# A change to a kernel

A Trainium2 kernel in Tile for eight cores. Each change is traced through the code before it is run; then its result is given, and at the end why.

## The inputs

From the reference program:

~~~python
kernel_name = 'mk_audio_tower_d1_tok_audfeat1024_r4_b59509'
~~~

The reference program's inputs, by name, type and shape, before any split over the cores:

~~~text
x: bfloat16 [64, 1, 750]
L0_tok_w1: bfloat16 [32, 1, 15]
L0_tok_b1: bfloat16 [32]
L0_tok_w2: bfloat16 [64, 32, 7]
L0_tok_b2: bfloat16 [64]
L0_tok_w3: bfloat16 [256, 64, 9]
L0_tok_b3: bfloat16 [256]
L0_tok_w4: bfloat16 [256, 8, 3]
L0_tok_b4: bfloat16 [256]
L0_tok_w5: bfloat16 [256, 256, 1]
L0_tok_b5: bfloat16 [256]
L0_tok_rope_freqs: bfloat16 [8]
L0_tok_norm_w: bfloat16 [256]
L0_attn_w_qkv: bfloat16 [256, 3072]
L0_attn_w_out: bfloat16 [1024, 256]
L0_attn_b_out: bfloat16 [256]
L0_attn_ln_gamma: bfloat16 [256]
L0_attn_ln_beta: bfloat16 [256]
L0_ffn_Wg: bfloat16 [256, 8]
L0_ffn_W1: bfloat16 [8, 256, 512]
L0_ffn_W2: bfloat16 [8, 512, 256]
~~~

## The kernel

This version passes the check below.

~~~python
import numpy as np
import ml_dtypes
import concourse.bass as bass
import concourse.tile as tile
from concourse import mybir
BF = mybir.dt.bfloat16
F32 = mybir.dt.float32
ACT = mybir.ActivationFunctionType
ALU = mybir.AluOpType
AX = mybir.AxisListType
CORES = ("core_a", "core_b", "hbm")
def input_shard_spec():
    return {"x": (CORES, None, None)}
def _consts():
    p = np.arange(128)
    gmask = (p[:, None] % 32) // 8 == np.arange(32)[None, :] // 8
    onehot = (p[:, None] % 16) // 2 == np.arange(8)[None, :]
    iota = np.tile(np.arange(8), (128, 1))
    sgn = np.tile(np.where(p % 2 == 0, 1, -1)[:, None], (1, 2))
    return np.concatenate([gmask, onehot, iota, sgn], 1).astype(ml_dtypes.bfloat16)
def kernel(tc, ins, outs):
    ET = mybir.EngineType
    with tc.manual_schedule(engines={ET.SP, ET.Activation, ET.DVE, ET.PE, ET.Pool}):
        _body(tc, ins, outs)
def _body(tc, ins, outs):
    nc = tc.nc
    V, S, G, T = nc.vector, nc.scalar, nc.gpsimd, nc.tensor
    out = outs[0]
    c1_d = nc.inline_tensor(_consts(), name="c1_d")
    def dap(name, offset, ap):
        return bass.AP(tensor=ins[name][:].tensor, offset=offset, ap=ap)
    def bc(ap, axis, n):
        a = [list(v) for v in ap.ap]
        a.insert(axis, [0, n])
        return bass.AP(tensor=ap.tensor, offset=ap.offset, ap=a)
    def bcol(ap):
        return bass.AP(tensor=ap.tensor, offset=ap.offset, ap=[list(ap.ap[0]), [0, 128]])
    with tc.sbuf_pool(name="sb", bufs=1) as sb:
        pools = []
        def push(name):
            pools.append(tc.psum_pool(name=name, bufs=1))
            pools.append(pools[-1].__enter__())
        def pop():
            pools.pop()
            pools.pop().__exit__(None, None, None)
        def t_(shape, dt, name):
            return sb.tile(shape, dt, name=name)
        def pt(name, dt=F32, bufs=4):
            return pools[-1].tile([128, 512 if dt == F32 else 1024], dt, name=name, tag="p", bufs=bufs)
        def pa(name, dt=F32, pool=1):
            return pools[pool].tile([128, 4, 512 if dt == F32 else 1024], dt, name=name, tag="A", bufs=1)
        def p8(name, dt=F32):
            return pt(name, dt, 8)
        fl = lambda x: x[:].rearrange("p a b -> p (a b)")
        f2 = lambda x: x.rearrange("p m n -> p (m n)")
        def warm(tile_, n):
            for o in range(0, n, tile_.shape[-1]):
                w = min(n - o, tile_.shape[-1])
                T.matmul(tile_[:, 0:w].rearrange("p (a n) -> p a n", n=128), lhsT=I, rhs=bc(I, 1, w // 128), start=True, stop=True, skip_group_check=True)
        frow = t_([128, 8], BF, "frow")
        xs = t_([8, 840], BF, "xs")
        w1p = t_([32, 64], BF, "w1p")
        w2n = t_([64, 32, 7], BF, "w2n")
        w3n = t_([128, 2, 64, 9], BF, "w3n")
        w3r = t_([128, 9, 64], BF, "w3r")
        w3a = [t_([128, 2, 128], BF, f"w3a{m}") for m in range(2)]
        w3b = [t_([128, 3, 128], BF, f"w3b{m}") for m in range(2)]
        z64 = t_([128, 64], BF, "z64")
        w4T = t_([128, 6, 128], BF, "w4T")
        w4n = t_([128, 2, 8, 3], BF, "w4n")
        w5n = t_([128, 2, 256], BF, "w5n")
        c1 = t_([128, 50], BF, "c1")
        sel = t_([128, 40], BF, "sel")
        pswap_t = t_([128, 128], BF, "pswap_t")
        masks = t_([128, 208], BF, "masks")
        vr = t_([128, 128], BF, "vr")
        vr2 = t_([128, 128], BF, "vr2")
        vr3 = t_([128, 128], BF, "vr3")
        brow1 = t_([128, 128], BF, "brow1")
        brow2 = t_([128, 128], BF, "brow2")
        vb = t_([128, 128], BF, "vb")
        nwp = t_([128, 2], BF, "nwp")
        gb = t_([128, 3, 2], BF, "gb")
        wg = t_([128, 2, 8], BF, "wg")
        wout = t_([128, 8, 256], BF, "wout")
        wqk = t_([128, 2, 2048], BF, "wqk")
        wvv = t_([128, 2, 1024], BF, "wvv")
        w1s = t_([128, 8, 2, 512], BF, "w1s")
        w2s = t_([128, 7, 4, 256], BF, "w2s")
        w2l = [t_([128, 2, 256], BF, f"w2l{i}") for i in range(2)]
        pswap, maskA, maskB = pswap_t[:], masks[:, 0:128], masks[:, 128:208]
        gmask, onehot, iota8, sgn = c1[:, 0:32], c1[:, 32:40], c1[0:40, 40:48], c1[:, 48:49]
        It = t_([128, 128], BF, "It")
        I = It[:]
        bmt = t_([128, 200], BF, "bmt")
        bm = bmt[:]
        onesA = t_([128, 128], BF, "onesA")
        onesB = t_([128, 128], BF, "onesB")
        onesN = t_([128, 128], BF, "onesN")
        one1 = t_([128, 32], BF, "one1")
        h2s = t_([128, 30, 8], BF, "h2s")
        h3p = t_([128, 2, 2, 7, 4], BF, "h3p")
        n1T = t_([128, 2, 2, 32], BF, "n1T")
        E = t_([128, 2, 8, 32], BF, "E")
        w2c = t_([128, 256], BF, "w2c")
        eps = t_([128, 4], F32, "eps")
        tc_ = t_([128, 2, 5, 8], F32, "tc_")
        ld, gd, ad = nc.sync.dma_start, G.dma_start, S.dma_start
        def vec_ld(q, v, i, nm_):
            q(out=v[2 * i:2 * i + 2, :], in_=dap(nm_, 0, [[128, 2], [1, 128]]))
        def row(v, r, n):
            return v[:], bc(I[:, r:r + 1], 2, n)[:, 0, :]
        S.preload_act_table_set("trig_and_small")
        V.memset(It[:], 1.0)
        V.memset(w1p[:], 0.0)
        V.memset(xs[:, 0:32], 0.0)
        V.memset(xs[:, 780:840], 0.0)
        V.memset(brow1[:], 0.0)
        V.memset(brow1[32:33, 0:96], -1.0e4)
        V.memset(brow1[64:65, 32:128], -1.0e4)
        V.memset(brow2[:], 0.0)
        V.memset(vr[:], 0.0)
        V.memset(vr3[:], 0.0)
        V.memset(vb[:], 0.0)
        wq = ins["L0_attn_w_qkv"]
        ld(out=frow[:], in_=dap("L0_tok_rope_freqs", 0, [[0, 128], [1, 8]]))
        ld(out=xs[:, 31:781], in_=ins["x"][:, 0, :])
        gd(out=w1p[:, 24:39], in_=ins["L0_tok_w1"][:, 0, :])
        ld(out=w3n[:], in_=ins["L0_tok_w3"][:, :, :].rearrange("(m p) c t -> p m c t", p=128))
        ld(out=brow1[0:1, :].rearrange("o (r c) -> o r c", r=4), in_=dap("L0_tok_b1", 0, [[0, 1], [0, 4], [1, 32]]))
        gd(out=w2n[:], in_=ins["L0_tok_w2"][:, :, :])
        G.affine_select(out=It[:], in_=It[:], pattern=[[-1, 128]], compare_op=ALU.is_equal, fill=0.0, base=0, channel_multiplier=1)
        gd(out=brow2[0:1, :].rearrange("o (r c) -> o r c", r=2), in_=dap("L0_tok_b2", 0, [[0, 1], [0, 2], [1, 64]]))
        vec_ld(gd, vr, 0, "L0_tok_norm_w")
        vec_ld(gd, vr3, 0, "L0_tok_b3")
        vec_ld(gd, vb, 0, "L0_tok_b4")
        ld(out=wqk[:, 0, 0:1024], in_=wq[0:128, 0:1024])
        V.memset(vr2[:], 0.0)
        ld(out=c1[:], in_=c1_d[:, :])
        ld(out=w4n[:], in_=ins["L0_tok_w4"][:, :, :].rearrange("(m p) c t -> p m c t", p=128))
        ld(out=wqk[:, 0, 1024:2048], in_=wq[0:128, 1024:2048])
        vec_ld(ld, vb, 1, "L0_tok_b5")
        ld(out=w5n[:], in_=ins["L0_tok_w5"][:, :, 0].rearrange("(m p) c -> p m c", p=128))
        ld(out=wout[:], in_=ins["L0_attn_w_out"][:, :].rearrange("(c p) n -> p c n", p=128))
        ld(out=wqk[:, 1], in_=wq[128:256, 0:2048])
        for i, nm_ in enumerate(("L0_attn_ln_gamma", "L0_attn_ln_beta", "L0_attn_b_out")):
            vec_ld(ld, vr2, i, nm_)
        ld(out=wg[:], in_=ins["L0_ffn_Wg"][:, :].rearrange("(k p) e -> p k e", p=128))
        ld(out=wvv[:], in_=wq[:, 2048:3072].rearrange("(k p) n -> p k n", p=128))
        for i in range(4):
            ld(out=w1s[:, 2 * i:2 * i + 2], in_=ins["L0_ffn_W1"][2 * i:2 * i + 2, :, :].rearrange("e (k p) n -> p e k n", p=128))
        for i, n in ((0, 2), (2, 2), (4, 2), (6, 1)):
            ld(out=w2s[:, i:i + n], in_=ins["L0_ffn_W2"][i:i + n, :, :].rearrange("e (k p) n -> p e k n", p=128))
        for i in range(2):
            ld(out=w2l[i][:], in_=ins["L0_ffn_W2"][7, 256 * i:256 * i + 256, :].rearrange("(k p) n -> p k n", p=128))
        xT = t_([128, 200], BF, "xT")
        w1T = t_([128, 128], BF, "w1T")
        V.memset(bm, 0.0)
        V.memset(bmt[0:1, :], 1.0)
        V.memset(bmt[32:33, 0:8], 1.0)
        V.memset(bmt[64:65, 192:200], 1.0)
        V.memset(xT[:], 0.0)
        V.memset(w1T[:], 0.0)
        for k in range(2):
            for t in range(5):
                V.memset(tc_[:, k, t, :], float(t / (2 * np.pi * (k + 1))))
        V.memset(z64[:], 0.0)
        V.memset(h3p[:], 0.0)
        zt = t_([128, 80], F32, "zt")
        zr = t_([128, 80], F32, "zr")
        sn = t_([128, 10, 8], F32, "sn")
        V.tensor_tensor(out=zt[:].rearrange("p (a f) -> p a f", f=8), in0=tc_[:].rearrange("p k t f -> p (k t) f"), in1=bc(frow[:], 1, 10), op=ALU.mult)
        V.tensor_scalar(out=zr[:], in0=zt[:], scalar1=12582912.0, scalar2=-12582912.0, op0=ALU.add, op1=ALU.add)
        V.tensor_tensor(out=zr[:], in0=zt[:], in1=zr[:], op=ALU.subtract)
        V.memset(w2c[:], 0.0)
        V.memset(h2s[:], 0.0)
        V.memset(w4T[:], 0.0)
        S.activation(out=sn[:].rearrange("p a f -> p (a f)"), in_=zr[:], func=ACT.Sin, scale=6.283185)
        S.preload_act_table_set("gelu_and_others")
        push("ps0")
        w3p = w3n[:, 0].rearrange("p c t -> p t c")
        w2p = w2n[:].rearrange("m c t -> m t c")
        w3f = w3r[:].rearrange("p t c -> p (t c)")
        pX = p8("pX", BF)
        for g in range(25):
            T.transpose(pX[0:39, 8 * g:8 * g + 8], xs[:, 32 * g:32 * g + 39], I[0:8, 0:8])
        V.tensor_copy(out=xT[0:39, :], in_=pX[0:39, 0:200])
        pW = p8("pW", BF)
        for j in range(4):
            T.transpose(pW[0:39, 32 * j:32 * j + 32], w1p[:, 24 - 8 * j:63 - 8 * j], I[0:32, 0:32])
        V.tensor_copy(out=w1T[0:39, :], in_=pW[0:39, 0:128])
        V.memset(n1T[:], 0.0)
        V.memset(E[:].rearrange("p h a n -> p (h a n)"), 0.0)
        G.tensor_copy(out=w3r[:], in_=w3n[:, 1].rearrange("p c t -> p t c"))
        sw = lambda x: x.rearrange("p (n two) -> p n two", two=2)
        for k in range(2):
            G.tensor_copy(out=sw(pswap)[:, :, k], in_=sw(I)[:, :, 1 - k])
        G.memset(masks[:], 0.0)
        G.tensor_copy(out=masks[0:4, 0:128].rearrange("p (r b) -> p r b", b=4), in_=bc(I[0:4, 0:4], 1, 32))
        G.tensor_scalar(out=masks[0:4, 128:208], in0=masks[0:4, 0:80], scalar1=-1.0, scalar2=1.0e30, op0=ALU.add, op1=ALU.mult)
        p1 = p8("p1")
        pB0 = [p8("pB0a", BF), p8("pB0b", BF)]
        pW2_ = p8("pW2_", BF)
        p2 = p8("p2")
        def t0(a, k):
            T.transpose(pB0[a // 2][64 * k:64 * k + 64, a % 2 * 128:a % 2 * 128 + 128], w3p[:, 2 * a + k, :], I)
        T.matmul(p1[:, 0:200], lhsT=brow1[:], rhs=bm, start=True, stop=False)
        T.matmul(p1[:, 0:200], lhsT=w1T[:], rhs=xT[:], start=False, stop=True)
        for k in range(7):
            o = 64 if k < 4 else 0
            T.transpose(pW2_[32 * (k % 4):32 * (k % 4) + 32, o:o + 64], w2p[:, k, :], I[0:64, 0:64])
        T.transpose(pW2_[96:128, 0:64], z64[0:64, 0:32], I[0:64, 0:64])
        V.tensor_copy(out=w2c[:, 64:192], in_=pW2_[:, 0:128])
        h1 = t_([128, 25, 8], BF, "h1")
        S.activation(out=fl(h1), in_=p1[:, 0:200], func=ACT.Gelu)
        for a in range(2):
            for k in range(2):
                t0(a, k)
        S.copy(out=fl(w3a[0]), in_=pB0[0][:, 0:256])
        T.matmul(p2[:, 0:184], lhsT=brow2[:], rhs=bm[:, 0:184], start=True, stop=False)
        for i, o in enumerate((128, 64, 0)):
            T.matmul(p2[:, 0:184], lhsT=w2c[:, o:o + 128], rhs=h1[:, i:i + 23, :].rearrange("p u b -> p (u b)"), start=False, stop=i == 2)
        S.activation(out=h2s[:, 4:27, :].rearrange("p u b -> p (u b)"), in_=p2[:, 0:184], func=ACT.Gelu)
        pN = p8("pN")
        T.matmul(pN[:, 0:2], lhsT=vr[:], rhs=I[:, 0:2], start=True, stop=True)
        for a in range(2, 4):
            for k in range(2):
                t0(a, k)
        T.transpose(pB0[1][0:64, 256:384], w3p[:, 8, :], I)
        T.transpose(pB0[1][64:128, 256:384], z64[:], I)
        S.copy(out=fl(w3b[0]), in_=pB0[1][:, 0:384])
        cf = t_([128, 10, 8], F32, "cf")
        cs = t_([128, 10], F32, "cs")
        cq = t_([128, 5], F32, "cq")
        nwq = t_([128, 2], F32, "nwq")
        nwf = t_([128, 2], F32, "nwf")
        cA = t_([128, 2, 2, 5, 4], BF, "cA")
        sB = t_([128, 2, 2, 5, 4], BF, "sB")
        pB1 = [p8("pB1a", BF), p8("pB1b", BF)]
        for a in range(4):
            T.transpose(pB1[a // 2][:, a % 2 * 128:a % 2 * 128 + 128], w3f[:, 128 * a:128 * a + 128], I)
        T.transpose(pB1[1][0:64, 256:384], w3f[:, 512:576], I)
        T.transpose(pB1[1][64:128, 256:384], z64[:], I)
        w4b = t_([128, 2, 3, 32], BF, "w4b")
        w4c = t_([128, 6, 32], BF, "w4c")
        for m in range(2):
            V.tensor_tensor(
                out=w4b[:, m].rearrange("p t (g i) -> p t g i", i=8), in0=bc(w4n[:, m].rearrange("p c t -> p t c"), 2, 4),
                in1=bc(gmask.rearrange("p (g i) -> p g i", i=8), 1, 3), op=ALU.mult)
        V.tensor_tensor(out=cf[:], in0=sn[:], in1=bc(onehot, 1, 10), op=ALU.mult)
        V.transpose(w4c[:].rearrange("p a n -> p (a n)"), w4b[:].rearrange("p m t n -> p (m t n)"))
        V.tensor_reduce(out=cs[:], in_=cf[:], axis=AX.X, op=ALU.add)
        V.tensor_copy(out=nwf[:], in_=pN[:, 0:2])
        V.scalar_tensor_tensor(out=cq[:], in0=cs[:, 5:10], scalar=-2.0, in1=cs[:, 5:10], op0=ALU.mult, op1=ALU.mult)
        V.tensor_copy(out=nwp[:], in_=nwf[:])
        V.tensor_scalar(out=cq[:], in0=cq[:], scalar1=1.0, scalar2=None, op0=ALU.add)
        def w4_out(q):
            V.tensor_copy(out=w4T[32 * q:32 * q + 32, :, 32 * q:32 * q + 32], in_=w4c[32 * q:32 * q + 32, :, :])
        V.tensor_copy(out=fl(w3a[1]), in_=pB1[0][:, 0:256])
        V.tensor_copy(out=fl(w3b[1]), in_=pB1[1][:, 0:384])
        w4_out(0)
        w4_out(1)
        w4_out(2)
        w4_out(3)
        w5T = t_([128, 2, 256], BF, "w5T")
        pB3 = [p8(f"pB3{k}", BF) for k in range(2)]
        def t5(k, copy):
            for m in range(2):
                T.transpose(pB3[k][:, m * 128:m * 128 + 128], w5n[:, m, 128 * k:128 * k + 128], I)
            copy(out=w5T[:, k, :], in_=pB3[k][:, 0:256])
        p3 = p8("p3")
        p4 = p8("p4")
        pN2 = p8("pN2")
        h2v = h2s[:].rearrange("p q (h b) -> p q h b", h=2)
        for m in range(2):
            T.matmul(p3[:, 40 * m:40 * m + 40], *row(vr3, m, 40), start=m == 0, stop=False, skip_group_check=True)
        T.matmul(pN2[:, 0:2], lhsT=pswap, rhs=nwp[:], start=True, stop=True)
        for m in range(2):
            if m:
                warm(p4, 128)
            o = p3[:, 40 * m:40 * m + 40].rearrange("p (h v b) -> p h v b", h=2, v=5)
            for a in range(4):
                r = h2v[:, 2 * a:2 * a + 21:5, :, :].rearrange("p q h b -> p h q b")
                T.matmul(o, lhsT=(w3a, w3b)[a // 2][m][:, a % 2, :], rhs=r, start=False, stop=False, skip_group_check=True)
            r = h2v[:, 8:29:5, :, :].rearrange("p q h b -> p h q b")
            T.matmul(o, lhsT=w3b[m][:, 2, :], rhs=r, start=False, stop=True, skip_group_check=True)
        h3f = h3p[:].rearrange("p m h v b -> p m h (v b)")
        S.activation(out=h3f[:, :, :, 4:24], in_=p3[:, 0:80].rearrange("p (m h n) -> p m h n", m=2, h=2), func=ACT.Gelu)
        t5(0, S.copy)
        ex4 = lambda a: bc(bc(a, 2, 4), 1, 2)
        t5(1, V.tensor_copy)
        V.tensor_scalar(out=nwq[:], in0=pN2[:, 0:2], scalar1=sgn, scalar2=None, op0=ALU.mult)
        for m in range(2):
            V.tensor_scalar(out=cA[:, m], in0=ex4(cq[:]), scalar1=nwf[:, m:m + 1], scalar2=None, op0=ALU.mult)
        for m in range(2):
            V.tensor_scalar(out=sB[:, m], in0=ex4(cs[:, 0:5]), scalar1=nwq[:, m:m + 1], scalar2=None, op0=ALU.mult)
        cAf = cA[:].rearrange("p m h t b -> p (m h t b)")
        sBf = sB[:].rearrange("p m h t b -> p (m h t b)")
        G.memset(onesA[:], 1.0 / 256)
        G.memset(onesB[:], 1.0e-5 / 256)
        G.memset(onesN[:], -1.0 / 256)
        for i, v in enumerate((1.0e-13, 1.0e-8, 1.0e-6, 1.0e-5)):
            G.memset(eps[:, i:i + 1], v)
        G.memset(one1[:], 1.0)
        G.memset(sel[:], 0.0)
        for g in range(4):
            h = g % 2
            G.tensor_copy(out=sel[32 * g:32 * g + 20, 20 * h:20 * h + 20], in_=I[32 * g:32 * g + 20, 32 * g:32 * g + 20])
        wt = [wout[:]]
        for n in (128, 64, 32, 16):
            nx = t_([128, 8, n], F32, f"wt{n}")
            G.tensor_tensor(out=nx[:], in0=wt[-1][:, :, 0:n], in1=wt[-1][:, :, n:2 * n], op=ALU.add)
            wt.append(nx[:])
        for m in range(2):
            T.matmul(p4[:, 40 * m:40 * m + 40], *row(vb, m, 40), start=m == 0, stop=False, skip_group_check=True)
        for m in range(2):
            o = p4[:, 40 * m:40 * m + 40]
            for k in range(3):
                T.matmul(o.rearrange("p (h n) -> p h n", h=2), lhsT=w4T[:, 3 * m + k, :], rhs=h3f[:, m, :, 4 * k:4 * k + 20], start=False, stop=k == 2, skip_group_check=True)
        h4 = t_([128, 2, 40], BF, "h4")
        S.activation(out=fl(h4), in_=p4[:, 0:80], func=ACT.Gelu)
        p5 = p8("p5")
        warm(p5, 384)
        for m in range(2):
            T.matmul(p5[:, 40 * m:40 * m + 40], *row(vb, 2 + m, 40), start=m == 0, stop=False, skip_group_check=True)
        for m in range(2):
            o = p5[:, 40 * m:40 * m + 40]
            for k in range(2):
                T.matmul(o, lhsT=w5T[:, k, 128 * m:128 * m + 128], rhs=h4[:, k, :], start=False, stop=k == 1, skip_group_check=True)
        h5 = t_([128, 2, 40], BF, "h5")
        S.activation(out=f2(h5[:]), in_=p5[:, 0:80], func=ACT.Gelu)
        S.preload_act_table_set("natural_log_exp_and_others")
        pop()
        push("psA")
        push("ps1")
        hA = t_([128, 2, 40], BF, "hA")
        hB = t_([128, 2, 40], BF, "hB")
        sq5 = t_([128, 2, 40], BF, "sq5")
        sqc = t_([128, 2, 40], BF, "sqc")
        cenb = t_([128, 2, 40], BF, "cenb")
        ms = t_([128, 8], F32, "ms")
        wbn = t_([128, 8], BF, "wbn")
        V.tensor_tensor(out=f2(hA[:]), in0=f2(h5[:]), in1=cAf, op=ALU.mult)
        V.tensor_tensor(out=f2(hB[:]), in0=f2(h5[:]), in1=sBf, op=ALU.mult)
        V.tensor_tensor(out=f2(sq5[:]), in0=f2(h5[:]), in1=f2(h5[:]), op=ALU.mult)
        pq = [pt("pq0"), pt("pq1")]
        pH = pt("pH")
        pS2 = pt("pS2")
        pS = pa("pS")[:, 0, :]
        warm(pH, 512)
        cenp = pH[:, 0:80].rearrange("p (m n) -> p m n", m=2)
        hup = pS2[:, 120:200].rearrange("p (m n) -> p m n", m=2)
        for i, (st, hx) in enumerate(((I, hA), (pswap, hB))):
            T.matmul(cenp, lhsT=st, rhs=hx[:], start=i == 0, stop=False)
            for k in range(2):
                T.matmul(cenp, lhsT=onesN[:], rhs=bc(hx[:, k, :], 1, 2), start=False, stop=i == 1 and k == 1)
        V.tensor_copy(out=f2(cenb[:]), in_=pH[:, 0:80])
        V.tensor_tensor(out=f2(sqc[:]), in0=f2(cenb[:]), in1=f2(cenb[:]), op=ALU.mult)
        for m in range(2):
            T.matmul(pS[:, 0:40], lhsT=onesB[:], rhs=sq5[:, m, :], start=m == 0, stop=False)
        def proj(b, cs_):
            for c in cs_:
                for w in range(2):
                    col = 1024 * w + 128 * (4 * b + c)
                    for k in range(2):
                        T.matmul(pq[b][:, (2 * c + w) * 40:(2 * c + w) * 40 + 40], lhsT=wqk[:, k, col:col + 128], rhs=cenb[:, k, :], start=k == 0, stop=k == 1)
        proj(0, range(2))
        for m in range(2):
            T.matmul(pS[:, 0:40], lhsT=onesA[:], rhs=sqc[:, m, :], start=False, stop=m == 1)
        proj(0, range(2, 4))
        proj(1, range(4))
        for m in range(2):
            T.matmul(pS2[:, 40:80], lhsT=onesA[:], rhs=sq5[:, m, :], start=m == 0, stop=m == 1)
        T.matmul(pS2[:, 104:110], lhsT=vr2[:], rhs=I[:, 0:6], start=True, stop=True)
        T.matmul(hup, lhsT=I, rhs=hA[:], start=True, stop=False)
        T.matmul(hup, lhsT=pswap, rhs=hB[:], start=False, stop=True)
        g1 = t_([128, 40], F32, "g1")
        r1 = t_([128, 40], F32, "r1")
        S.activation(out=g1[:], in_=pS[:, 0:40], func=ACT.Ln, bias=eps[:, 0:1])
        qk = t_([128, 8, 2, 40], BF, "qk")
        pqv = [p[:, 0:320].rearrange("p (c w n) -> p c w n", w=2, n=40) for p in pq]
        S.copy(out=qk[:, 0:4, 0, :], in_=pqv[0][:, :, 0, :])
        S.activation(out=g1[:], in_=g1[:], func=ACT.Exp, scale=-0.5)
        S.copy(out=qk[:, 4:8, 0, :], in_=pqv[1][:, :, 0, :])
        S.activation(out=r1[:], in_=pS2[:, 40:80], func=ACT.Ln, bias=eps[:, 1:2])
        S.activation(out=r1[:], in_=r1[:], func=ACT.Exp, scale=-0.5)
        dg = t_([128, 2, 128], BF, "dg")
        gng = t_([128, 2], BF, "gng")
        for b in range(2):
            V.tensor_tensor(out=qk[:, 4 * b:4 * b + 4, 1, :], in0=pqv[b][:, :, 1, :], in1=bc(g1[:], 1, 4), op=ALU.mult)
        V.tensor_tensor(out=n1T[:, :, :, 0:20], in0=cenb[:].rearrange("p m (h n) -> p m h n", h=2), in1=bc(g1[:].rearrange("p (h n) -> p h n", h=2), 1, 2), op=ALU.mult)
        V.tensor_copy(out=gb[:].rearrange("p a b -> p (a b)"), in_=pS2[:, 104:110])
        g1c = t_([128, 1], F32, "g1c")
        gj = t_([128, 40], F32, "gj")
        V.scalar_tensor_tensor(out=gj[:], in0=g1[:], scalar=float(32 ** -0.5), in1=sel[:], op0=ALU.mult, op1=ALU.mult, accum_out=g1c[:])
        btc = t_([128, 2], F32, "btc")
        hr = t_([128, 2, 40], F32, "hr")
        hcr = t_([128, 2, 40], F32, "hcr")
        hrb = t_([128, 2, 40], F32, "hrb")
        hrc = t_([128, 2, 40], F32, "hrc")
        pS4 = pa("pS4")
        for j in range(4):
            T.matmul(pS4[:, j, 0:80], lhsT=maskA, rhs=maskB, start=True, stop=False, skip_group_check=True)
        for c in range(8):
            c2i, x = c // 2, c % 2
            for half in range(2):
                g = 2 * x + half
                for j in range(4):
                    T.matmul(
                        pS4[32 * g:32 * g + 20, j, 20 * c2i:20 * c2i + 20],
                        lhsT=qk[32 * j:32 * j + 32, c, 0, 20 * half:20 * half + 20],
                        rhs=qk[32 * j:32 * j + 32, c, 1, 20 * half:20 * half + 20],
                        start=False, stop=True, skip_group_check=True, tile_position=(32 * j, 32 * g),
                    )
        wv = wvv[:].rearrange("p k (c x n) -> p k c x n", c=4, x=2)
        pV = pt("pV")
        for x in range(2):
            for k in range(2):
                T.matmul(pV[64 * x:64 * x + 64, :], lhsT=n1T[:, k].rearrange("p h n -> p (h n)"), rhs=wv[:, k, :, x, :], start=k == 0, stop=k == 1)
        for m in range(2):
            T.matmul(pS2[:, 112:113], lhsT=onesA[:], rhs=gb[:, 1, m:m + 1], start=False, stop=m == 1, skip_group_check=True)
        pD = pt("pD")
        warm(pD, 2048)
        S4v = pS4[:, :, 0:80].rearrange("p j (c n) -> p j c n", c=4)
        mx = t_([128, 2, 4, 2], F32, "mx")
        sc = t_([128, 2, 8, 20], F32, "sc")
        PT = t_([128, 2, 8, 32], BF, "PT")
        vs = [t_([128, 256], BF, f"vs{hf}") for hf in range(2)]
        sh = lambda hf: S4v[:, :, 2 * hf:2 * hf + 2, :]
        for hf in range(2):
            V.tensor_reduce(out=mx[:, hf], in_=sh(hf), axis=AX.X, op=ALU.max)
        for hf in range(2):
            V.tensor_tensor(out=sc[:, hf].rearrange("p (j c) n -> p j c n", j=4), in0=sh(hf), in1=bc(mx[:, hf], 3, 20), op=ALU.subtract)
            S.activation(out=E[:, hf, :, 0:20], in_=sc[:, hf], func=ACT.Exp, scale=g1c[:, 0:1])
        for hf in range(2):
            S.copy(out=vs[hf][:], in_=pV[:, 256 * hf:256 * hf + 256])
        V.tensor_tensor(out=hcr[:], in0=cenp, in1=bc(r1[:], 1, 2), op=ALU.mult)
        V.tensor_tensor(out=hr[:], in0=hup, in1=bc(r1[:], 1, 2), op=ALU.mult)
        V.tensor_tensor(out=btc[:], in0=gb[:, 1, :], in1=bc(pS2[:, 112:113], 1, 2)[:, :, 0], op=ALU.subtract)
        for hf in range(2):
            V.transpose(PT[:, hf].rearrange("p a n -> p (a n)"), E[:, hf].rearrange("p a n -> p (a n)"))
        V.tensor_reduce(out=ms[:], in_=wt[-1], axis=AX.X, op=ALU.add)
        V.tensor_scalar(out=wbn[:], in0=ms[:], scalar1=-1.0 / 256, scalar2=None, op0=ALU.mult)
        G.tensor_tensor(out=hrc[:], in0=hcr[:], in1=bc(btc[:], 2, 40), op=ALU.add)
        G.tensor_tensor(out=hrb[:], in0=hr[:], in1=bc(gb[:, 1, :], 2, 40), op=ALU.add)
        pop()
        push("psB")
        pO = [pa("pO0"), pa("pO1", pool=3)]
        rec = [t_([128, 4, 40], F32, f"rec{hf}") for hf in range(2)]
        oT = [t_([128, 4, 40], BF, f"oT{hf}") for hf in range(2)]
        for hf in range(2):
            for j in range(4):
                for g in range(4):
                    T.matmul(
                        pO[hf][32 * j:32 * j + 32, g, 0:40].rearrange("p (c n) -> p c n", c=2),
                        lhsT=one1[32 * g:32 * g + 20, :], rhs=PT[32 * g:32 * g + 20, hf, 2 * j:2 * j + 2, 0:20],
                        start=True, stop=True, skip_group_check=True, tile_position=(32 * g, 32 * j),
                    )
            for j in range(4):
                for g in range(4):
                    for c in range(2):
                        T.matmul(
                            pO[hf][32 * j:32 * j + 32, g, 40 + 20 * c:60 + 20 * c],
                            lhsT=vs[hf][32 * g:32 * g + 20, 128 * c + 32 * j:128 * c + 32 * j + 32], rhs=PT[32 * g:32 * g + 20, hf, 2 * j + c, 0:20],
                            start=True, stop=True, skip_group_check=True, tile_position=(32 * g, 32 * j),
                        )
        for hf in range(2):
            S.activation(out=rec[hf][:], in_=pO[hf][:, :, 0:40], func=ACT.Ln)
            S.activation(out=rec[hf][:], in_=rec[hf][:], func=ACT.Exp, scale=-1.0)
            V.tensor_tensor(out=oT[hf][:], in0=pO[hf][:, :, 40:80], in1=rec[hf][:], op=ALU.mult)
        for m in range(2):
            V.tensor_scalar(out=dg[:, m, :], in0=I, scalar1=gb[:, 0, m:m + 1], scalar2=None, op0=ALU.mult)
        V.tensor_scalar(out=gng[:], in0=gb[:, 0, :], scalar1=-1.0 / 256, scalar2=None, op0=ALU.mult)
        pW2 = pa("pW2")[:, 0, :]
        oTv = [o[:].rearrange("p (x h) (c n) -> p x h c n", x=2, c=2) for o in oT]
        aov = pW2[:, 0:80].rearrange("p (m n) -> p m n", m=2)
        for m in range(2):
            T.matmul(pW2[:, 40 * m:40 * m + 40], *row(vr2, 4 + m, 40), start=m == 0, stop=False, skip_group_check=True)
        for m in range(2):
            T.matmul(aov, lhsT=bcol(gb[:, 2, m:m + 1]), rhs=bc(onesN[:, 0:40], 1, 2), start=False, stop=False, skip_group_check=True)
        for c in range(8):
            r = oTv[c // 4][:, c % 2, :, (c // 2) % 2, :]
            T.matmul(pW2[:, 0:80].rearrange("p (m h n) -> p m h n", m=2, h=2), lhsT=bcol(wbn[:, c:c + 1]), rhs=bc(r, 1, 2), start=False, stop=False, skip_group_check=True)
            for m in range(2):
                o = pW2[:, 40 * m:40 * m + 40]
                T.matmul(o.rearrange("p (h n) -> p h n", h=2), lhsT=wout[:, c, 128 * m:128 * m + 128], rhs=r, start=False, stop=c == 7, skip_group_check=True)
        warm(pO[1][:, 3, 128:512], 512)
        sqa = t_([128, 2, 40], BF, "sqa")
        aob = t_([128, 2, 40], BF, "aob")
        S.activation(out=f2(sqa[:]), in_=pW2[:, 0:80], func=ACT.Square)
        V.tensor_copy(out=f2(aob[:]), in_=pW2[:, 0:80])
        pop()
        push("ps2")
        pT_ = pt("pT_")
        pT2 = pt("pT2")
        for m in range(2):
            T.matmul(pT_[:, 0:40], lhsT=onesA[:], rhs=sqa[:, m, :], start=m == 0, stop=m == 1)
        t1c = pT2[:, 0:80].rearrange("p (m n) -> p m n", m=2)
        for m in range(2):
            T.matmul(t1c, lhsT=bcol(gng[:, m:m + 1]), rhs=bc(aob[:, m, :], 1, 2), start=m == 0, stop=False, skip_group_check=True)
        for m in range(2):
            T.matmul(t1c[:, m, :], lhsT=dg[:, m, :], rhs=aob[:, m, :], start=False, stop=True, skip_group_check=True)
        g2 = t_([128, 40], F32, "g2")
        S.activation(out=g2[:], in_=pT_[:, 0:40], func=ACT.Ln, bias=eps[:, 2:3])
        S.activation(out=g2[:], in_=g2[:], func=ACT.Exp, scale=-0.5)
        t1 = t_([128, 2, 40], F32, "t1")
        V.tensor_tensor(out=t1[:], in0=aov, in1=bc(gb[:, 0, :], 2, 40), op=ALU.mult)
        h2c = t_([128, 2, 40], F32, "h2c")
        n2 = t_([128, 2, 40], BF, "n2")
        V.tensor_tensor(out=h2c[:], in0=t1c, in1=bc(g2[:], 1, 2), op=ALU.mult)
        V.tensor_tensor(out=f2(n2[:]), in0=f2(h2c[:]), in1=f2(hrc[:]), op=ALU.add)
        sq2 = t_([128, 2, 40], BF, "sq2")
        V.tensor_tensor(out=f2(sq2[:]), in0=f2(n2[:]), in1=f2(n2[:]), op=ALU.mult)
        h2r = t_([128, 2, 40], F32, "h2r")
        h2b = t_([128, 2, 40], BF, "h2b")
        G.tensor_tensor(out=h2r[:], in0=t1[:], in1=bc(g2[:], 1, 2), op=ALU.mult)
        for m in range(2):
            perm = lambda x: x.rearrange("p (h t b) -> p h t b", h=2, t=5)
            G.tensor_tensor(out=h2b[:, m, :].rearrange("p (h b t) -> p h t b", h=2, b=4), in0=perm(h2r[:, m, :]), in1=perm(hrb[:, m, :]), op=ALU.add)
        warm(pT_, 1024)
        pR = pt("pR")
        for k in range(2):
            T.matmul(pR[0:40, 0:8], lhsT=n2[:, k, :], rhs=wg[:, k, :], start=k == 0, stop=k == 1)
        cbs = t_([128, 8, 40], BF, "cbs")
        hE = [t_([128, 2, 4, 40], BF, f"hE{b}") for b in range(4)]
        hQ = [t_([128, 2, 4, 40], BF, f"hQ{b}") for b in range(4)]
        hbt = lambda x: x.rearrange("p (h t b) -> p h b t", h=2, t=5)
        flat = lambda x: x[:].rearrange("p e c n -> p (e c n)")
        pEA = pa("pEA")
        pU = pt("pU")
        pE = [pEA[:, 1, :], pt("pE1"), pt("pE2"), pEA[:, 2, :]]
        pC = pt("pC")
        pRes = pt("pRes")
        def w1_mm(b):
            for ei in range(2):
                for hc in range(4):
                    o = pE[b][:, 160 * ei + 40 * hc:160 * ei + 40 * hc + 40].rearrange("p (h b t) -> p h b t", h=2, b=4)
                    for k in range(2):
                        T.matmul(o, lhsT=w1s[:, 2 * b + ei, k, 128 * hc:128 * hc + 128], rhs=hbt(n2[:, k, :]), start=k == 0, stop=k == 1)
        def relu(b):
            S.activation(out=flat(hE[b]), in_=pE[b][:, 0:320], func=ACT.Relu)
        def sq(b):
            V.tensor_tensor(out=flat(hQ[b]), in0=flat(hE[b]), in1=flat(hE[b]), op=ALU.mult)
        def comb(e, n=2):
            q4 = hQ[e // 2][:, e % 2:e % 2 + n]
            V.tensor_tensor(out=q4, in0=q4, in1=bc(cbs[:, e:e + n, :], 2, 4), op=ALU.mult)
        lg = t_([40, 8], F32, "lg")
        lgm = t_([40, 8], F32, "lgm")
        m8 = t_([40, 8], F32, "m8")
        i8 = t_([40, 8], mybir.dt.uint32, "i8")
        em2 = t_([40, 2, 8], F32, "em2")
        em = t_([40, 8], F32, "em")
        ex = t_([40, 8], F32, "ex")
        zs = t_([40, 4], F32, "zs")
        g3 = t_([40, 3], F32, "g3")
        cb = t_([128, 8], BF, "cb")
        h2T = t_([40, 256], F32, "h2T")
        V.memset(cb[:], 0.0)
        for m in range(2):
            T.matmul(pU[0:40, 0:1], lhsT=sq2[:, m, :], rhs=onesA[:, 0:1], start=m == 0, stop=m == 1)
        for b in range(3):
            w1_mm(b)
        S.activation(out=g3[:, 0:1], in_=pU[0:40, 0:1], func=ACT.Ln, bias=eps[0:40, 3:4])
        S.activation(out=g3[:, 1:2], in_=g3[:, 0:1], func=ACT.Exp, scale=-0.5)
        V.tensor_copy(out=lg[:], in_=pR[0:40, 0:8])
        V.max(out=m8[:], in_=lg[:])
        V.max_index(out=i8[:], in_max=m8[:], in_values=lg[:])
        V.tensor_scalar(out=lgm[:], in0=lg[:], scalar1=m8[:, 0:1], scalar2=None, op0=ALU.subtract)
        V.tensor_tensor(out=em2[:], in0=bc(i8[:, 0:2], 2, 8), in1=bc(iota8, 1, 2), op=ALU.is_equal)
        V.tensor_tensor(out=em[:], in0=em2[:, 0, :], in1=em2[:, 1, :], op=ALU.max)
        S.activation(out=ex[:], in_=lgm[:], func=ACT.Exp, scale=g3[:, 1:2], accum_out=zs[:, 0:1])
        V.scalar_tensor_tensor(out=cb[0:40, :], in0=em[:], scalar=1.0, in1=ex[:], op0=ALU.mult, op1=ALU.mult, accum_out=zs[:, 1:2])
        relu(0)
        for e in range(8):
            T.matmul(pC[:, 40 * e:40 * e + 40].rearrange("p (h b t) -> p h b t", h=2, b=4), lhsT=bcol(cb[:, e:e + 1]), rhs=hbt(I[:, 0:40]), start=True, stop=True)
        w1_mm(3)
        for m in range(2):
            T.matmul(pRes[0:40, 128 * m:128 * m + 128], lhsT=h2b[:, m, :], rhs=I, start=True, stop=True)
        relu(1)
        S.copy(out=cbs[:].rearrange("p e n -> p (e n)"), in_=pC[:, 0:320])
        relu(2)
        relu(3)
        S.activation(out=flat(hQ[3]), in_=flat(hE[3]), func=ACT.Square)
        S.activation(out=g3[:, 2:3], in_=g3[:, 0:1], func=ACT.Exp, scale=-1.0)
        S.copy(out=h2T[:], in_=pRes[0:40, 0:256])
        sq(0)
        G.tensor_tensor(out=flat(hQ[1]), in0=flat(hE[1]), in1=flat(hE[1]), op=ALU.mult)
        comb(0)
        sq(2)
        comb(2)
        comb(4)
        comb(6)
        V.scalar_tensor_tensor(out=zs[:, 2:3], in0=zs[:, 0:1], scalar=1.0e-8, in1=zs[:, 1:2], op0=ALU.mult, op1=ALU.add)
        V.reciprocal(out=zs[:, 3:4], in_=zs[:, 2:3])
        V.tensor_tensor(out=zs[:, 3:4], in0=zs[:, 3:4], in1=g3[:, 2:3], op=ALU.mult)
        pAcc = pt("pAcc")
        acc = pAcc[:, 0:80].rearrange("p (m n) -> p m n", m=2)
        for e in range(7):
            for m in range(2):
                for hc in range(4):
                    T.matmul(acc[:, m, :], lhsT=w2s[:, e, hc, 128 * m:128 * m + 128], rhs=hQ[e // 2][:, e % 2, hc, :], start=e == 0 and m == 0 and hc == 0, stop=e == 6 and hc == 3, skip_group_check=True)
        yb = t_([128, 2, 40], BF, "yb")
        S.copy(out=f2(yb[:]), in_=pAcc[:, 0:80])
        pF = [pt("pF0"), pt("pF1")]
        mine = t_([40, 256], BF, "mine")
        def wide(m, w, hcs, start, stop):
            for hc in hcs:
                T.matmul(pF[m][0:40, 0:128], lhsT=hQ[3][:, w[0], hc, :], rhs=w[1](hc)[:, 128 * m:128 * m + 128], start=start and hc == hcs[0], stop=stop and hc == hcs[-1])
        e7 = (1, lambda hc: w2l[hc // 2][:, hc % 2, :])
        for h in range(2):
            for m in range(2):
                wide(m, e7, range(2 * h, 2 * h + 2), h == 0, False)
        for m in range(2):
            T.matmul(pF[m][0:40, 0:128], lhsT=yb[:, m, :], rhs=I, start=False, stop=True)
        for m in range(2):
            V.scalar_tensor_tensor(out=mine[:, 128 * m:128 * m + 128], in0=pF[m][0:40, 0:128], scalar=zs[:, 3:4], in1=h2T[:, 128 * m:128 * m + 128], op0=ALU.mult, op1=ALU.add)
        every = t_([40, 8, 256], BF, "every")
        with tc.collective(replica_groups=[list(range(8))], shared_outs=[every[:]], sems=1) as cc:
            (recv,) = cc.sems
            cc.remote_dma_broadcast_einops(every[:], mine[:], remote_sem=recv, repeat="R p f -> S p R f")
            cc.wait_inc(recv, 16, acquire=[every[:]])
        ov = out[:, :, :].rearrange("(r b) t f -> (b t) r f", r=8)
        nc.sync.dma_start(out=ov, in_=every[:])
        pop()
        pop()
~~~

## The check

Each version is built for the chip and then run in the instruction-level simulator with its race detector on. The run must end, and the outputs must be finite and agree with the reference within bounds. A version can fail by a data race, a semaphore race, a deadlock, NaN or inf, wrong values, a read of memory that it has not written, or a refusal by the build. The simulator fills memory that was never written with NaN and refuses most reads of bytes that still belong to an earlier tile. Tile gives a tile its slot at its first write; tiles of one tag take their slots in the order in which the code first writes them, while other ready work may be reordered; a deadlock over slots is found when the kernel is built. The race detector takes semaphore waits and drains, with what follows from them, as order. Queue order serves between TensorE's matmuls and transposes, except in the row-tile case below; on another engine it does not order a compute instruction's write after an earlier compute instruction's read, whatever the distance. It also counts as data races, when nothing orders them, two engines on one PSUM bank and 32-partition quadrant, reads included; two matmuls from different row tiles of one tiling mode into one bank and quadrant; and two Pool instructions in which different Q7 cores both read or both write the same 16 partitions, the cores being counted from each operand's start partition. A wait on an engine's compute instruction covers its earlier compute instructions. Most reads of SBUF or PSUM bytes last written under another tensor's name are refused, padding included.

## Change 1, to the kernel above

~~~diff
--- before.py
+++ after.py
@@ -530,7 +530,7 @@
         pU = pt("pU")
         pE = [pEA[:, 1, :], pt("pE1"), pt("pE2"), pEA[:, 2, :]]
         pC = pt("pC")
-        pRes = pt("pRes")
+        pRb = pt("pRb")
         def w1_mm(b):
             for ei in range(2):
                 for hc in range(4):
@@ -554,7 +554,9 @@
         zs = t_([40, 4], F32, "zs")
         g3 = t_([40, 3], F32, "g3")
         cb = t_([128, 8], BF, "cb")
-        h2T = t_([40, 256], F32, "h2T")
+        rw = t_([128, 1], BF, "rw")
+        rb = t_([128, 40], BF, "rb")
+        V.memset(rw[:], 0.0)
         V.memset(cb[:], 0.0)
         for m in range(2):
             T.matmul(pU[0:40, 0:1], lhsT=sq2[:, m, :], rhs=onesA[:, 0:1], start=m == 0, stop=m == 1)
@@ -574,25 +576,25 @@
         for e in range(8):
             T.matmul(pC[:, 40 * e:40 * e + 40].rearrange("p (h b t) -> p h b t", h=2, b=4), lhsT=bcol(cb[:, e:e + 1]), rhs=hbt(I[:, 0:40]), start=True, stop=True)
         w1_mm(3)
-        for m in range(2):
-            T.matmul(pRes[0:40, 128 * m:128 * m + 128], lhsT=h2b[:, m, :], rhs=I, start=True, stop=True)
+        S.activation(out=g3[:, 2:3], in_=g3[:, 0:1], func=ACT.Exp, scale=-1.0)
         relu(1)
         S.copy(out=cbs[:].rearrange("p e n -> p (e n)"), in_=pC[:, 0:320])
         relu(2)
         relu(3)
+        S.copy(out=rb[:], in_=pRb[:, 0:40])
         S.activation(out=flat(hQ[3]), in_=flat(hE[3]), func=ACT.Square)
-        S.activation(out=g3[:, 2:3], in_=g3[:, 0:1], func=ACT.Exp, scale=-1.0)
-        S.copy(out=h2T[:], in_=pRes[0:40, 0:256])
+        V.scalar_tensor_tensor(out=zs[:, 2:3], in0=zs[:, 0:1], scalar=1.0e-8, in1=zs[:, 1:2], op0=ALU.mult, op1=ALU.add)
+        V.reciprocal(out=zs[:, 3:4], in_=zs[:, 2:3])
         sq(0)
+        V.tensor_tensor(out=rw[0:40, :], in0=zs[:, 3:4], in1=g3[:, 2:3], op=ALU.mult)
+        T.matmul(pRb[:, 0:40].rearrange("p (h b t) -> p h b t", h=2, b=4), lhsT=bcol(rw[:]), rhs=hbt(I[:, 0:40]), start=True, stop=True)
         G.tensor_tensor(out=flat(hQ[1]), in0=flat(hE[1]), in1=flat(hE[1]), op=ALU.mult)
         comb(0)
         sq(2)
         comb(2)
         comb(4)
         comb(6)
-        V.scalar_tensor_tensor(out=zs[:, 2:3], in0=zs[:, 0:1], scalar=1.0e-8, in1=zs[:, 1:2], op0=ALU.mult, op1=ALU.add)
-        V.reciprocal(out=zs[:, 3:4], in_=zs[:, 2:3])
-        V.tensor_tensor(out=zs[:, 3:4], in0=zs[:, 3:4], in1=g3[:, 2:3], op=ALU.mult)
+        V.tensor_tensor(out=hQ[3][:, 1], in0=hQ[3][:, 1], in1=bc(rb[:], 1, 4), op=ALU.mult)
         pAcc = pt("pAcc")
         acc = pAcc[:, 0:80].rearrange("p (m n) -> p m n", m=2)
         for e in range(7):
@@ -600,20 +602,22 @@
                 for hc in range(4):
                     T.matmul(acc[:, m, :], lhsT=w2s[:, e, hc, 128 * m:128 * m + 128], rhs=hQ[e // 2][:, e % 2, hc, :], start=e == 0 and m == 0 and hc == 0, stop=e == 6 and hc == 3, skip_group_check=True)
         yb = t_([128, 2, 40], BF, "yb")
-        S.copy(out=f2(yb[:]), in_=pAcc[:, 0:80])
+        V.tensor_tensor(out=yb[:], in0=acc, in1=bc(rb[:], 1, 2), op=ALU.mult)
         pF = [pt("pF0"), pt("pF1")]
         mine = t_([40, 256], BF, "mine")
         def wide(m, w, hcs, start, stop):
             for hc in hcs:
                 T.matmul(pF[m][0:40, 0:128], lhsT=hQ[3][:, w[0], hc, :], rhs=w[1](hc)[:, 128 * m:128 * m + 128], start=start and hc == hcs[0], stop=stop and hc == hcs[-1])
         e7 = (1, lambda hc: w2l[hc // 2][:, hc % 2, :])
-        for h in range(2):
-            for m in range(2):
-                wide(m, e7, range(2 * h, 2 * h + 2), h == 0, False)
-        for m in range(2):
-            T.matmul(pF[m][0:40, 0:128], lhsT=yb[:, m, :], rhs=I, start=False, stop=True)
-        for m in range(2):
-            V.scalar_tensor_tensor(out=mine[:, 128 * m:128 * m + 128], in0=pF[m][0:40, 0:128], scalar=zs[:, 3:4], in1=h2T[:, 128 * m:128 * m + 128], op0=ALU.mult, op1=ALU.add)
+        for m in range(2):
+            T.matmul(pF[m][0:40, 0:128], lhsT=h2b[:, m, :], rhs=I, start=True, stop=False)
+            wide(m, e7, range(2), False, False)
+        for m in range(2):
+            T.matmul(pF[m][0:40, 0:128], lhsT=yb[:, m, :], rhs=I, start=False, stop=False)
+        for m in range(2):
+            wide(m, e7, range(2, 4), False, True)
+        S.copy(out=mine[:, 0:128], in_=pF[0][0:40, 0:128])
+        V.tensor_copy(out=mine[:, 128:256], in_=pF[1][0:40, 0:128])
         every = t_([40, 8, 256], BF, "every")
         with tc.collective(replica_groups=[list(range(8))], shared_outs=[every[:]], sems=1) as cc:
             (recv,) = cc.sems
~~~

### Trace

1. The diff in order.
   - Hunk 1: the PSUM tile `pRes` becomes `pRb` (pool ps2, tag "p", 4 slots, one bank each).
   - Hunk 2: `h2T` [40,256] F32 goes; `rw` [128,1] BF and `rb` [128,40] BF come, with `V.memset(rw[:], 0.0)`.
   - Hunk 3: the two `pRes` transposes and the `h2T` copy go. The Exp into `g3[:, 2:3]` moves ahead of `relu(1)`. `S.copy(out=rb[:], in_=pRb[:, 0:40])` enters after `relu(3)`. The `zs` chain moves ahead of `sq(0)`. The final product now goes to `rw[0:40, :]`, and a matmul into `pRb` follows. A multiply of `hQ[3][:, 1]` by `rb` follows `comb(6)`.
   - Hunk 4: `yb` becomes a Vector multiply by `rb`. The `pF` groups open with `h2b` times I, and two plain copies write `mine`.

2. Tiles of tag "p" in ps2, by first write: `pT_`, `pT2`, `pR`, `pU`, `pE1`, `pE2`, `pC`, then `pRb`, likely in the slot of `pU`, then `pAcc`, `pF0`, `pF1`. `pRb` takes the place in the sequence that `pRes` had, after `pU`. The last reader of `pU` is the Ln into `g3[:, 0:1]`, early on ScalarE. `pAcc` needs `pE1`, last read by `relu(1)`. `pF0` and `pF1` need the slots of `pC`, read by the `cbs` copy, and of `pE2`, read by `relu(2)`. By this count the slots themselves have no cycle.

3. `rw`: are rows 40 to 127 written? `V.memset(rw[:], 0.0)` covers all 128, and the multiply then fills 0:40. The operand `bcol(rw[:])` is [128, step 0 x 128], the form used for `cb[:, e:e + 1]`. Contraction over 128 rows with `hbt(I[:, 0:40])` gives out[p, n] = rw[perm(n)], in (h b t) order. That matches the column order of `hQ` and `yb`. No NaN enters from `rw`.

4. Inputs of `rw`: `zs[:, 0:1]` comes from the Exp accumulator and `zs[:, 1:2]` from the `cb` instruction, both earlier in the code. `g3[:, 2:3]` is written before `relu(1)`, hence before the multiply that reads it. That move is closed by text order and the dependencies that Tile derives from it.

5. `pRb`: which instruction touches it first? The printed sequence after `w1_mm(3)` is: Exp to `g3`, `relu(1)`, the copy to `cbs`, `relu(2)`, `relu(3)`, `S.copy(out=rb[:], in_=pRb[:, 0:40])`, Square to `hQ[3]`, two Vector operations on `zs`, `sq(0)`, the `rw` multiply, and only then `T.matmul(pRb[:, 0:40]...)`. Thus the read is issued before the only write of `pRb`.

6. Could the machine still run the copy after the matmul? Dependencies are recorded per instruction as the code issues them. When the copy is recorded, no access to `pRb` exists, so there is no writer to wait for. The matmul is recorded later and sees an earlier reader, so the edge is write-after-read: the matmul waits for the copy. `tc.manual_schedule` names Activation and PE among its engines; on its face it keeps the written order on each queue and does not turn this edge round. No explicit dependency appears in the printed lines.

7. What bytes does the copy find? A tile gets its slot at its first write, and `pRb` has none before this read. Whichever bank the read resolves to, its bytes were last written under another name, or never. The likely slot of step 2 held `pU`, whose matmul filled only `pU[0:40, 0:1]`; the copy asks for 128 partitions by 40 columns. By the slot count, the bytes are either those of an earlier tile or unwritten. The check refuses such a read before any arithmetic on `rb` matters. If the build handled a read without a slot by itself, the result would be a refusal there or a slot cycle, since the matmul that would allocate waits for the copy; the printed lines do not show that handling.

8. Consumers of `rb`: the multiply on `hQ[3][:, 1]` and the `yb` multiply would both carry the stale content. The later matmul into `pRb` has no reader after it, which confirms that the real value never reaches `rb`.

9. Remaining places. The weights: experts 0 to 6 are scaled through `yb` and expert 7 through `hQ[3][:, 1]`, after `comb(6)` applied `cbs` to both slots, so the scaling would be complete. The `pF[m]` groups: `h2b` with `start=True` opens each bank, the rest pass False, and `wide(m, e7, range(2, 4), False, True)` ends each. Each group holds its own bank, so no clearing of another group's bits occurs, as the Trainium skill's PSUM page requires. The final copies read different banks, ScalarE on `pF[0]` and VectorE on `pF[1]`, into disjoint halves of `mine`. The `yb` operand `in0=acc` is the sole PSUM input of that Vector instruction, since `rb` is in SBUF; that page allows at most one.

10. Weighing: scaling, accumulation groups and slot reuse hold. The fault of steps 5 to 7 is met on every schedule: `rb` is copied from `pRb` ahead of its only write. The forecast is a refused read of bytes that `pRb` never wrote, with a refusal at build or a slot deadlock as the lesser alternatives.

Verdict before the run: it reads memory that it has not written, or goes out of bounds (chance of passing: 4 in 100).

### Result

The version read memory that it had not written, or went out of bounds.

~~~text
concourse.bass_interp.WorkerFailure: Worker process crashed during simulation: 1 (exit code 1), 2 (exit code 1), 3 (exit code 1), 4 (exit code 1), 5 (exit code 1), 6 (exit code 1), 7 (exit code 1), 8 (exit code 1)
Worker 1 raised RuntimeError: Attempt to read data for psum tensor pRb_806 (id: 36) accessed memory that's potentially conflicting with
- pO1_614 (line 51, id: 26)
- pU_802 (line 49, id: 32)
~~~

## Why change 1 failed

Another version passed the same check. Against the failing version:

~~~diff
--- before.py
+++ after.py
@@ -581,13 +581,13 @@
         S.copy(out=cbs[:].rearrange("p e n -> p (e n)"), in_=pC[:, 0:320])
         relu(2)
         relu(3)
-        S.copy(out=rb[:], in_=pRb[:, 0:40])
-        S.activation(out=flat(hQ[3]), in_=flat(hE[3]), func=ACT.Square)
         V.scalar_tensor_tensor(out=zs[:, 2:3], in0=zs[:, 0:1], scalar=1.0e-8, in1=zs[:, 1:2], op0=ALU.mult, op1=ALU.add)
         V.reciprocal(out=zs[:, 3:4], in_=zs[:, 2:3])
         sq(0)
         V.tensor_tensor(out=rw[0:40, :], in0=zs[:, 3:4], in1=g3[:, 2:3], op=ALU.mult)
         T.matmul(pRb[:, 0:40].rearrange("p (h b t) -> p h b t", h=2, b=4), lhsT=bcol(rw[:]), rhs=hbt(I[:, 0:40]), start=True, stop=True)
+        S.copy(out=rb[:], in_=pRb[:, 0:40])
+        S.activation(out=flat(hQ[3]), in_=flat(hE[3]), func=ACT.Square)
         G.tensor_tensor(out=flat(hQ[1]), in0=flat(hE[1]), in1=flat(hE[1]), op=ALU.mult)
         comb(0)
         sq(2)
~~~

The failing version issues `S.copy(out=rb[:], in_=pRb[:, 0:40])` straight after `relu(3)`. The only write of `pRb`, `T.matmul(pRb[:, 0:40]...)`, comes later, after the `zs` chain, `sq(0)` and the `rw` multiply. When the copy is recorded there is no writer to wait for; the later matmul becomes the one that follows the read.

Tag "p" has `bufs=4`. By first writes the order is `pT_`, `pT2`, `pR`, `pU`, `pE1`, `pE2`, `pC`, so `pRb` comes eighth, and the message shows it on the slot of `pU`. The copy reads 128 partitions by 40 columns, but `pU` was written only at `pU[0:40, 0:1]`; the bank likely holds mostly `pO1` data from the closed `psB` pool. Hence the message names both `pU_802` and `pO1_614` as owners. The deciding rule, stated in the check and enforced by the message, is that most reads of bytes last written under another name are refused, this copy's among them.

The hunk moves the copy, with the Square behind it, after the matmul. That is a cure: `rb` now receives the reciprocal weights. A chip would be harmed (not run): the Trainium skill's PSUM page says nothing resets data within a process, so `rb` would hold stale values and both the `hQ[3]` and `yb` products would be wrong.

The trace in hindsight. The forecast was right. Steps 5 to 7 decided it: the copy of `pRb` precedes its only write, with nothing earlier to depend on, and the slot is that of `pU`. The slot count of step 2 agrees with the message naming `pU_802`. Step 7 left open whether the bytes were an earlier tile's or unwritten: the message lists `pO1_614` and `pU_802`. The build refusal and slot cycle that steps 7 and 10 kept as alternatives rested on builder handling not printed; the result settles them, since the program reached the simulator. The closures in steps 3, 4 and 9 are borne out in the simulator by the passing version, which keeps those lines.

To carry over. When a change adds a PSUM tile whose copy-out is placed among moved lines, check that its first access in code order is the write, because Tile takes a read with no earlier writer as having nothing to wait for.
